# A change to a kernel

A Trainium2 kernel in raw Bass. Each change is traced through the code before it is run; then its result is given, and at the end why.

## The inputs

From the reference program:

~~~python
kernel_name = 'mk_vit_tower_cls_d2_tok_img1024_r4_6027a5'
~~~

The reference program's inputs, by name, type and shape:

~~~text
x: float32 [16, 64, 256, 4]
cls_tok: float32 [1, 1, 256]
L0_tok_Wq_w: float32 [64, 64]
L0_tok_Wq_b: float32 [64]
L0_tok_Wk_w: float32 [64, 64]
L0_tok_Wk_b: float32 [64]
L0_tok_Wv_w: float32 [64, 64]
L0_tok_Wv_b: float32 [64]
L0_tok_w_bias: float32 [256, 256]
L0_tok_out_w: float32 [256, 256]
L0_tok_out_b: float32 [256]
L0_tok_ln_g: float32 [256]
L0_tok_ln_b: float32 [256]
L0_tok_local_mask: bool [256, 256]
L0_attn_W_k: float32 [256, 256]
L0_attn_W_v: float32 [256, 256]
L0_attn_W_q: float32 [256, 256]
L0_ffn_gate_w: float32 [8, 256]
L0_ffn_gate_b: float32 [8]
L0_ffn_w1: float32 [8, 256, 1024]
L0_ffn_b1: float32 [8, 1024]
L0_ffn_w3: float32 [8, 256, 1024]
L0_ffn_b3: float32 [8, 1024]
L0_ffn_w2: float32 [8, 512, 256]
L0_ffn_b2: float32 [8, 256]
L0_ffn_sw1: float32 [256, 1024]
L0_ffn_sb1: float32 [1024]
L0_ffn_sw3: float32 [256, 1024]
L0_ffn_sb3: float32 [1024]
L0_ffn_sw2: float32 [512, 256]
L0_ffn_sb2: float32 [256]
L1_attn_W_Q: float32 [256, 256]
L1_attn_W_K: float32 [256, 256]
L1_attn_W_V: float32 [256, 256]
L1_attn_W_O: float32 [256, 256]
L1_ffn_w_gate: float32 [1024, 256]
L1_ffn_w_up: float32 [1024, 256]
L1_ffn_w_down: float32 [256, 1024]
~~~

## The kernel

This version passes the check below. Parts that the changes do not touch are left out, as marked.

~~~python
from contextlib import ExitStack
import concourse.bass as bass
from concourse import mybir
P = 128
D = 256
NB = 16
L = 256
C = 64
HT = 4
NT = 2 * NB + 2
CLS = 2 * NB
EPS = 1e-5
E = 8
I = 512
MT = 256
ROUTED = 2 * NB * (L + 1) // MT + E
# ... lines 17 to 19 left out
MAGIC = 1.5 * 2 ** 23
F32 = mybir.dt.float32
BF16 = mybir.dt.bfloat16
I32 = mybir.dt.int32
U8 = mybir.dt.uint8
U32 = mybir.dt.uint32
F32R = mybir.dt.float32r
# ... lines 27 to 32 stand in the diff
    def round(self, n):
        assert self.k in (0, self.per), (self.k, self.per)
        self.base, self.k = n * self.per, 0
    def then_wait(self, instruction, passed=None):
        instruction.then_inc(self.sem, 1)
        self.k += 1
        value = self.base + self.k
        if passed:
            if not isinstance(value, int):
                value = self.engine.to_reg(value)
            self.engine.wait_ge(*passed)
        self.engine.wait_ge(self.sem, value)
class Memory:
    def __init__(self, nc, stack, prefix):
        self.nc, self.stack, self.prefix = nc, stack, prefix
    def sb(self, name, shape, dt=F32):
        return self.stack.enter_context(self.nc.sbuf_tensor(self.prefix + name, shape, dt))
    def ps(self, name, shape, dt=F32):
        return self.stack.enter_context(self.nc.psum_tensor(self.prefix + name, shape, dt))
    def sem(self, name):
        return self.nc.alloc_semaphore(self.prefix + name)
def over(ap, axis, count):
    a = ap.unsqueeze(axis)
    shape = list(a.shape)
    shape[axis] = count
    return a.broadcast_to(shape)
def tokenizer(nc, H, args):
    with ExitStack() as stack:
        m = Memory(nc, stack, "tok_")
        wqkv = m.sb("wqkv", [C + 1, 3 * C])
# ... lines 63 to 70 left out
        xa = [m.sb(f"xa{b}", [C + 1, HT, L]) for b in range(2)]
# ... lines 72 to 79 left out
        stats = m.sb("stats", [P, 2, 6])
# ... lines 81 to 88 left out
        ps_h = m.ps("ps_h", [P, 2, D])
# ... lines 90 to 113 left out
        def exists(n):
            return not isinstance(n, int) or 0 <= n < NB
# ... lines 116 to 123 left out
        block = stack.enter_context(nc.Block())
        @block.sync
        def _(sp):
# ... lines 127 to 134 left out
            sp.dma_start(H[0:NB, CLS, :], args["cls_row"].partition_broadcast(NB)).then_inc(class_in, 16)
            def load_channels(n, b):
                if not isinstance(n, int) or n >= 2:
                    sp.wait_ge(qkv_done, n - 1)
                sp.dma_start(xa[b][:, :, :], args["tok_x"][bass.ds(n, 1)].rearrange(
                    "o c (h l) -> (o c) h l", h=HT)).then_inc(xa_in[b], 16)
            def load_residual(n, b):
                if not isinstance(n, int) or n >= 2:
                    sp.wait_ge(normed, n - 1)
                sp.dma_start(xr[b][:, :, :], args["tok_xr"][bass.ds(n, 1)].rearrange(
# ... lines 145 to 159 left out
        def _(pool):
            nc.gpsimd.memset(H[:, CLS:NT, :], 0.0).then_inc(zeroed, 1)
# ... lines 162 to 169 left out
            steps = Steps(pool, m.sem("pool_ln"), 2)
            with pool.Fori(0, NB // 2) as i:
                for b in range(2):
# ... lines 173 to 183 left out
                    nc.gpsimd.tensor_tensor(H[:, bass.ds(2 * n, 2), :], hn[b][:, :, :],
                                            over(shift[:, :], 1, 2), ALU.add).then_inc(h_written, 1)
        @block.tensor
        def _(pe):
            pe.wait_ge(weights_in, 7 * 16)
            def project(n, b):
                pe.wait_ge(xa_in[b], 8 * (n - b) + 16)
                if not isinstance(n, int) or n > 0:
                    pe.wait_ge(exps_done, n)
                    pe.wait_ge(mix_done, n)
                for s in range(2):
                    for h in range(HT):
                        last = nc.tensor.matmul(ps_qkv[:, s, h, 0:3 * C], xa[b][:, h, s * P:(s + 1) * P],
                                                wqkv[:, :], start=True, stop=True)
                last.then_inc(qkv_done, 1)
            def mixed(n):
                pe.wait_ge(mix_done, n + 1)
                if not isinstance(n, int) or n > 0:
# ... lines 202 to 214 left out
            def put_out(n):
                pe.wait_ge(yT_copied, n + 1)
                if not isinstance(n, int) or n > 0:
                    pe.wait_ge(var_done, n)
                for s in range(2):
                    for c in range(2):
                        last = nc.tensor.matmul(ps_h[:, s, :], yT[:, c, s * P:(s + 1) * P], outw[:, c, :],
# ... lines 222 to 237 left out
        def _(act):
            act.wait_ge(mask_steps, 2)
            nc.scalar.activation(ew[:, :, :], ew[:, :, :], ACT.Exp).then_inc(ew_ready, 1)
            def exps(n, b):
                act.wait_ge(qkv_done, n + 1)
                if not isinstance(n, int) or n > 0:
                    act.wait_ge(nd_done, n)
                for s in range(2):
                    nc.scalar.activation(mix[:, s, 1, :].rearrange("p (h c) -> p h c", h=HT),
                                         ps_qkv[:, s, :, C:2 * C], ACT.Exp)
                    last = nc.scalar.activation(eq[b][:, s, :].rearrange("p (h c) -> p h c", h=HT),
                                                ps_qkv[:, s, :, 0:C], ACT.Exp, scale=-1.0)
                last.then_inc(exps_done, 1)
            def copy(n):
                act.wait_ge(yT_done, n + 1)
                nc.scalar.activation(yT[:, :, :], ps_yT[:, :, :], ACT.Copy).then_inc(yT_copied, 1)
            def turn(n, b):
                if exists(n - 1):
                    copy(n - 1)
                if exists(n + 1):
                    exps(n + 1, 1 - b)
            exps(0, 0)
            all_turns(act, turn)
        @block.vector
        def _(dve):
# ... lines 263 to 266 left out
            y_chain = Steps(dve, y_steps, 2)
            norm_chain = Steps(dve, norm_steps, 2)
            def weigh(n):
                dve.wait_ge(exps_done, n + 1)
                for s in range(2):
                    last = nc.vector.tensor_tensor(
                        mix[:, s, 0, :].rearrange("p (h c) -> p h c", h=HT), ps_qkv[:, s, :, 2 * C:3 * C],
# ... lines 274 to 282 left out
            def moments(n, b):
# ... lines 284 to 286 left out
                norm_chain.then_wait(nc.vector.tensor_tensor(hres[:, :, :], ps_h[:, :, :], xr[b][:, :, :], ALU.add))
# ... lines 288 to 310 left out
def recurrence(nc, H, xs, args):
# ... lines 312 to 315 left out
    with ExitStack() as stack:
# ... lines 317 to 322 left out
        stats = m.sb("stats", [P, 2, 6])
# ... lines 324 to 334 left out
        S = m.sb("S", [P, U, BW, BW])
# ... lines 336 to 354 left out
        consts = m.sem("consts")
# ... lines 356 to 379 left out
        def exists(n, last=NB - 1):
            return not isinstance(n, int) or 0 <= n <= last
# ... lines 382 to 389 left out
        block = stack.enter_context(nc.Block())
        @block.sync
        def _(sp):
            sp.dma_start(w[:, :, :], args["rec_w"].rearrange("(c p) n -> p c n", p=P)).then_inc(weights_in, 16)
            sp.wait_ge(row_copied, 1)
            sp.dma_start(row_dram.unsqueeze(0), row[:, :]).then_inc(row_out, 16)
            sp.wait_ge(row_out, 16)
            sp.wait_ge(consts, 6)
            for b in range(2):
                sp.dma_start(kvq[b][0:NBLK, :, U - 1, :],
                             row_dram.rearrange("(c b j) -> b c j", c=3, j=BW)).then_inc(row_in, 16)
            sp.wait_ge(zero_ready, 1)
            xs_v = xs[0:ROUTED * MT, :].rearrange("(p g r) d -> g p (r d)", p=P, r=8)
            chunks = ROUTED * MT // P // 8
            with sp.Fori(0, chunks) as g:
                sp.dma_start(xs_v[bass.ds(g, 1)].rearrange("o p d -> (o p) d"), zero_rows[:, :])\
                    .then_inc(xs_zeroed, 16)
            sp.wait_ge(out_done, NB + 2)
            sp.dma_start(ocls_dram.rearrange("n (b j) -> b n j", j=BW), ocls[:, :, :]).then_inc(ocls_out, 16)
            sp.wait_ge(ocls_out, 16)
            sp.dma_start(ocls_rows[:, :], ocls_dram).then_inc(ocls_in, 16)
            sp.wait_ge(ocls_in, 16)
            sp.wait_ge(xs_zeroed, 16 * chunks)
        @block.gpsimd
        def _(pool):
            pool.sem_inc(out_done, 2)
            nc.gpsimd.memset(mhalf[:, :], -0.5).then_inc(consts, 1)
            nc.gpsimd.memset(eps[:, :], EPS).then_inc(consts, 1)
            nc.gpsimd.memset(half[:, :], 0.5).then_inc(consts, 1)
            nc.gpsimd.memset(ident[:, :], 0.0).then_inc(consts, 1)
            for b in range(2):
                nc.gpsimd.memset(kvq[b][:, :, U - 1, :], 0.0).then_inc(consts, 1)
            pool.wait_ge(consts, 6)
# ... lines 423 to 425 left out
            rstd_steps = Steps(pool, m.sem("pool_rstd"), 1)
            out_steps = Steps(pool, m.sem("pool_out"), 4)
# ... lines 428 to 435 left out
            def gate(n, b):
# ... lines 437 to 445 left out
                nc.gpsimd.tensor_copy(ocls[:, bass.ds(n, 1), :], o[0:NBLK, U - 1:U, :]).then_inc(out_done, 1)
# ... lines 447 to 462 left out
        def _(pe):
# ... lines 464 to 515 left out
        def _(act):
            def copy_xT(k):
                act.wait_ge(xT_done, k + 1)
                nc.scalar.activation(xT[:, :, :], ps_xT[:, :, :], ACT.Copy).then_inc(xT_copied, 1)
# ... lines 520 to 534 left out
            def read_out(n, b, g):
# ... lines 536 to 541 left out
                nc.scalar.activation(sq[b][:, lo:hi], sums, ACT.Copy).then_inc(gate_done[g], 1)
# ... lines 543 to 559 left out
            nc.scalar.activation(row[:, :].rearrange("p (c d) -> p c d", c=3), ps_kvq[0:1, 0, :, :],
                                 ACT.Copy).then_inc(row_copied, 1)
# ... lines 562 to 568 left out
        def _(dve):
            stat_steps = Steps(dve, m.sem("dve_stat"), 1)
            cls_squared = m.sem("dve_cls_squared")
            kn_steps = Steps(dve, m.sem("dve_kn"), 3)
            change_steps = [Steps(dve, m.sem(f"dve_change{g}"), 2) for g in range(2)]
# ... lines 574 to 603 left out
            def change(n, b, g):
# ... lines 605 to 610 left out
                steps.then_wait(nc.vector.tensor_tensor(delta[:, lo:hi], kvq[b][:, 1, lo:hi], sk, ALU.subtract))
# ... lines 612 to 645 left out
            dve.wait_ge(consts, 3)
# ... lines 647 to 656 left out
def route(nc, H, xn, place, share, whose, shared_w, args):
    with ExitStack() as stack:
# ... lines 659 to 671 left out
        stats = m.sb("stats", [P, 2, 6])
# ... lines 673 to 696 left out
        consts = m.sem("consts")
# ... lines 698 to 711 left out
        def exists(k):
            return not isinstance(k, int) or k < PAIRS
# ... lines 714 to 720 left out
        block = stack.enter_context(nc.Block())
        @block.sync
        def _(sp):
            sp.dma_start(gw[:, :, :], args["gate_wT"].rearrange("(c p) e -> p c e", p=P)).then_inc(consts_in, 16)
            sp.dma_start(gb[:, :], args["gate_b"].partition_broadcast(P)).then_inc(consts_in, 16)
            sp.dma_start(earlier[:, :], args["earlier"]).then_inc(consts_in, 16)
            sp.dma_start(first_wins[:, :], args["first_wins"].partition_broadcast(P)).then_inc(consts_in, 16)
            sp.dma_start(is_token[:, :], args["is_token"]).then_inc(consts_in, 16)
            sp.dma_start(tile_no[:, :], args["tile_no"].partition_broadcast(P)).then_inc(consts_in, 16)
            sp.dma_start(shared_w[:, :], args["experts"][E]).then_inc(shared_w_in, 16)
            sp.wait_ge(shared_w_in, 16)
        @block.gpsimd
        def _(pool):
            nc.gpsimd.memset(mhalf[:, :], -0.5).then_inc(consts, 1)
            nc.gpsimd.memset(eps[:, :], EPS).then_inc(consts, 1)
            nc.gpsimd.memset(ones[:, :], 1.0).then_inc(consts, 1)
            nc.gpsimd.memset(one_row[:, :], 1.0).then_inc(consts, 1)
            nc.gpsimd.memset(ident[:, :], 0.0).then_inc(consts, 1)
            pool.wait_ge(consts, 5)
            nc.gpsimd.affine_select(out=ident[:, :], in_=ident[:, :], compare_op=ALU.not_equal, fill=1.0,
                                    base=0, pattern=[[-1, P]], channel_multiplier=1).then_inc(ident_done, 1)
            steps = Steps(pool, m.sem("pool_rstd"), 1)
            with pool.Fori(0, PAIRS) as k:
                steps.round(k)
                pool.wait_ge(var_done, k + 1)
                steps.then_wait(nc.gpsimd.tensor_tensor(rstd[:, :], mv[:, :, 1], eps[:, :], ALU.add))
                nc.gpsimd.tensor_tensor(rstd[:, :], rstd[:, :], mhalf[:, :], ALU.pow).then_inc(rstd_done, 1)
        @block.tensor
        def _(pe):
# ... lines 750 to 777 left out
        def _(act):
            def copy_x(k, b):
                act.wait_ge(xn_done, k + 1)
                nc.scalar.activation(xn[:, bass.ds(2 * k, 2), :], xp[b][:, :, :], ACT.Copy)
                act.wait_ge(xT_done, k + 1)
                if not isinstance(k, int) or k >= 2:
                    act.wait_ge(lg_done, k - 1)
                nc.scalar.activation(xT[b][:, :, :], ps_xT[:, :, :], ACT.Copy).then_inc(xT_copied, 1)
            def turn(k, b):
                if exists(k + 1):
                    copy_x(k + 1, 1 - b)
            copy_x(0, 0)
            all_turns(act, turn)
            act.wait_ge(less_max, 1)
            nc.scalar.activation(scores[:, :, :], scores[:, :, :], ACT.Exp).then_inc(exp_done, 1)
        @block.vector
        def _(dve):
            stat_steps = Steps(dve, m.sem("dve_stat"), 1)
# ... lines 796 to 813 left out
            def turn(k, b):
# ... lines 815 to 819 left out
                nc.vector.tensor_copy(logits[:, bass.ds(2 * k, 2), :], ps_lg[:, :, :]).then_inc(lg_copied, 1)
# ... lines 821 to 825 left out
            one = Steps(dve, m.sem("dve_route"), 100)
# ... lines 827 to 880 left out
def experts(nc, H, xn, xs, ys, place, share, whose, shared_w, args):
# ... lines 882 to 920 left out
    with ExitStack() as stack:
# ... lines 922 to 944 left out
        w_in = [m.sem(f"w_in{u}") for u in range(2)]
# ... lines 946 to 954 left out
        down_done = m.sem("down_done")
# ... lines 956 to 961 left out
        block = stack.enter_context(nc.Block())
        @block.sync
        def _(sp):
            sp.dma_start(b2[2][:, :], args["experts_b2"][E:E + 1, :].broadcast_to([P, D])).then_inc(shared_b2_in, 16)
            def load(before, t, after):
                if t.shared:
                    return
                first = isinstance(t.g, int) and t.g == 0
                e = sp.value_load(whose[0:1, bass.ds(t.row, 1)], min_val=0, max_val=E - 1)
                sp.wait_ge(xT_done, t.n - 1)
                sp.dma_start(xrow[t.b][:, :, :], xs_v[bass.ds(t.row, 1)].rearrange("o p s d -> (o p) s d"))\
                    .then_inc(x_in[t.b], 16)
                if not first:
                    sp.wait_ge(down_done, t.n - t.gap + 1)
                sp.dma_start(wt[t.w][:, :], args["experts"][bass.ds(e, 1)].rearrange("o p n -> (o p) n"))\
                    .then_inc(w_in[t.w], 16)
                if not first:
                    sp.wait_ge(y_copied, t.n - t.gap + 2)
                sp.dma_start(b2[t.w][:, :], args["experts_b2"][bass.ds(e, 1), :].broadcast_to([P, D]))\
                    .then_inc(w_in[t.w], 16)
            sp.wait_ge(rows_out, 16 * 2 * TOKEN_TILES)
            all_tiles(sp, load)
        @block.gpsimd
        def _(pool):
            zeroed = m.sem("zeroed")
            nc.gpsimd.memset(ident[:, :], 0.0).then_inc(zeroed, 1)
            pool.wait_ge(zeroed, 1)
            nc.gpsimd.affine_select(out=ident[:, :], in_=ident[:, :], compare_op=ALU.not_equal, fill=1.0,
                                    base=0, pattern=[[-1, P]], channel_multiplier=1).then_inc(ident_done, 1)
            for t in range(TOKEN_TILES):
                n = P if t < CLS else NB
                for k in range(2):
                    pool.indirect_dma_start(
                        out=xs, out_offset=bass.IndirectOffsetOnAxis(ap=place[k][0:n, t, :], axis=0),
                        in_=xn[0:n, t, :], in_offset=None).then_inc(rows_out, 16)
            for b in range(2):
                pool.wait_ge(y_out[b], 16 * (GROUPS + 1))
            for t in range(TOKEN_TILES):
                n = P if t < CLS else NB
                if t >= RING:
                    pool.wait_ge(added, t - RING + 1)
                for k in range(2):
                    pool.indirect_dma_start(
                        out=routed[0:n, t % RING, k, :], out_offset=None, in_=ys,
                        in_offset=bass.IndirectOffsetOnAxis(ap=place[k][0:n, t, :], axis=0))\
                        .then_inc(gathered[t % RING], 16)
        @block.tensor
        def _(pe):
# ... lines 1010 to 1019 left out
            def up(t, h, first):
                if h == 0:
                    if not t.shared:
                        pe.wait_ge(w_in[t.w], 32 * t.g + 32)
# ... lines 1024 to 1033 left out
            def down(t):
# ... lines 1035 to 1040 left out
                last.then_inc(down_done, 1)
# ... lines 1042 to 1055 left out
        def _(act):
            def copy(t):
                act.wait_ge(xT_done, t.n + 1)
                nc.scalar.activation(xT[t.b][:, :, :], ps_xT[:, :, :], ACT.Copy).then_inc(xT_copied, 1)
            def chunk(t, h, first):
# ... lines 1061 to 1064 left out
                for k in range(2):
                    last = nc.scalar.activation(x3[:, k, :], ps_up[h % 2][:, 1, k, :], ACT.Identity,
                                                bias=b13[t.w][:, h, 1, k:k + 1])
                last.then_inc(x3_done, 1)
                act.wait_ge(half_gate, q + 1)
                nc.scalar.activation(th[:, :], glc[:, 0, :], ACT.Tanh, scale=1.702).then_inc(th_done, 1)
            def store(t):
                act.wait_ge(y_copied, t.n + 2)
                act.dma_start(ys_v[bass.ds(t.row, 1)].rearrange("o p s d -> (o p) s d"), yrow[t.b][:, :, :])\
                    .then_inc(y_out[t.b], 16)
            def take(t):
                nc.scalar.activation(xrow[t.b][:, :, :], xn[:, bass.ds(2 * t.i, 2), :], ACT.Copy).then_inc(x_taken, 1)
# ... lines 1077 to 1091 left out
        def _(dve):
            head_steps = Steps(dve, m.sem("dve_head"), 1)
            tail_steps = Steps(dve, m.sem("dve_tail"), 1)
# ... lines 1095 to 1115 left out
            def copy_y(t):
                dve.wait_ge(down_done, t.n + 1)
# ... lines 1118 to 1152 left out
def queries_keys_values(nc, H, qkv, class_keys, vcls, args):
    G = AH // 2
    with ExitStack() as stack:
# ... lines 1156 to 1162 left out
        stats = m.sb("stats", [P, 2, 6])
# ... lines 1164 to 1175 left out
        consts = m.sem("consts")
# ... lines 1177 to 1193 left out
        def exists(k, last=PAIRS - 1):
            return not isinstance(k, int) or k <= last
# ... lines 1196 to 1202 left out
        block = stack.enter_context(nc.Block())
        @block.sync
        def _(sp):
            sp.dma_start(w[:, :, :], args["att_w"].rearrange("(c p) n -> p c n", p=P)).then_inc(consts_in, 16)
            sp.dma_start(cos[:, :, :], args["rope_cos"].rearrange("(s p) j -> p s j", p=P)).then_inc(consts_in, 16)
            sp.dma_start(sin[:, :, :], args["rope_sin"].rearrange("(s p) j -> p s j", p=P)).then_inc(consts_in, 16)
            sp.wait_ge(v_copied, PAIRS + 2)
            sp.dma_start(vcls, qkv[0:NB, CLS, 2 * D:3 * D]).then_inc(vcls_out, 16)
            sp.wait_ge(vcls_out, 16)
        @block.gpsimd
        def _(pool):
            pool.sem_inc(added, 1)
            nc.gpsimd.memset(mhalf[:, :], -0.5).then_inc(consts, 1)
            nc.gpsimd.memset(eps[:, :], EPS).then_inc(consts, 1)
            nc.gpsimd.memset(ident[:, :], 0.0).then_inc(consts, 1)
            pool.wait_ge(consts, 3)
# ... lines 1219 to 1222 left out
            steps = Steps(pool, m.sem("pool_rstd"), 1)
# ... lines 1224 to 1241 left out
        def _(pe):
# ... lines 1243 to 1275 left out
        def _(act):
            act.sem_inc(v_copied, 2)
            def copy_x(k, b):
# ... lines 1279 to 1281 left out
                nc.scalar.activation(xT[b][:, :, :], ps_xT[:, :, :], ACT.Copy).then_inc(xT_copied, 1)
# ... lines 1283 to 1303 left out
        def _(dve):
            stat_steps = Steps(dve, m.sem("dve_stat"), 1)
# ... lines 1306 to 1350 left out
            nc.vector.tensor_tensor(kpad[:, :, DH:2 * DH], ps_qk[0][:, 0, 1, :].rearrange("p (h j) -> p h j", h=AH),
                                    kpad[:, :, 0:DH], ALU.subtract).then_inc(kpad_done, 1)
def attention(nc, qkv, class_keys, vcls, args):
    R = AH // 2
    QK = 0.25
    K = 3 * DH
    with ExitStack() as stack:
# ... lines 1358 to 1403 left out
        def exists(n):
            return not isinstance(n, int) or n < NB
        block = stack.enter_context(nc.Block())
        @block.sync
        def _(sp):
            sp.dma_start(vc[:, :], vcls[0:1, :].broadcast_to([P, D])).then_inc(vc_in, 16)
            with sp.Fori(1, NB) as n:
                sp.wait_ge(o_read, n + 1)
                sp.dma_start(vc[:, :], vcls[bass.ds(n, 1), :].broadcast_to([P, D])).then_inc(vc_in, 16)
        @block.gpsimd
        def _(pool):
# ... lines 1415 to 1425 left out
            steps = Steps(pool, m.sem("pool_high"), 1)
            def split(n, r, first):
                if not first:
                    pool.wait_ge(turned, R * n + r - 1)
                tiles = bass.ds(2 * n, 2)
# ... lines 1431 to 1438 left out
                for a in range(2):
# ... lines 1440 to 1442 left out
                    last = nc.gpsimd.tensor_tensor(to[:, a, :, :, slot * DH:(slot + 1) * DH], x,
                                                   to[:, a, :, :, 0:DH], ALU.subtract)
# ... lines 1445 to 1451 left out
        def _(pe):
# ... lines 1453 to 1460 left out
            def class_scores(n, nb):
                pe.wait_ge(qk_copied, R * n + R + 1)
                pe.wait_ge(pT_copied, R * n + 1)
                for s in range(2):
                    for g in range(R):
                        last = nc.tensor.matmul(ps_c[:, s, 2 * g:2 * g + 2], qkT[nb][:, g, 0, s, :],
                                                class_keys[:, g, :, bass.ds(n, 1)].bitcast(F32R),
# ... lines 1468 to 1493 left out
            def values(n, r):
# ... lines 1495 to 1497 left out
                for hh in range(2):
                    h = 2 * r + hh
                    p = pT[r % 2]
                    v = [qkv[:, bass.ds(2 * n + s, 1), 2 * D + h * DH:2 * D + (h + 1) * DH] for s in range(2)]
# ... lines 1502 to 1521 left out
        def _(act):
            act.sem_inc(exp_done, 2)
            act.sem_inc(qk_copied, 1)
            def copy_qk(n, nb, r):
                act.wait_ge(turned, R * n + r + 1)
                nc.scalar.activation(qkT[nb][:, r], ps_n[:, :, :, :], ACT.Copy).then_inc(qk_copied, 1)
            def sequence(n, nb):
                for r in range(R):
                    act.wait_ge(nmx_done, R * n + r + 1)
                    if not isinstance(n, int) or n > 0 or r >= 2:
                        act.wait_ge(pT_done, R * n + r + 1)
                    for hh in range(2):
                        h = 2 * r + hh
                        nc.scalar.activation(pr[r % 2][:, hh, 0:P], ps_s[r % 2][:, hh, 0:P], ACT.Exp,
                                             bias=nmx[:, h, 0:1], scale=QK, accum_out=weights[nb][:, 0, h:h + 1])
                        last = nc.scalar.activation(pr[r % 2][:, hh, P:3 * P], ps_s[r % 2][:, hh, P:3 * P], ACT.Exp,
                                                    bias=nmx[:, h, 1:2], scale=QK,
# ... lines 1539 to 1543 left out
                nc.scalar.activation(pc[:, :, :], pc[:, :, :], ACT.Exp, scale=QK).then_inc(pc_done, 1)
# ... lines 1545 to 1549 left out
        def _(dve):
            mx_steps = Steps(dve, m.sem("dve_mx"), 2)
            out_steps = Steps(dve, m.sem("dve_out"), 1)
# ... lines 1553 to 1564 left out
            def copy_pT(n, r):
# ... lines 1566 to 1568 left out
                elif not isinstance(n, int) or n > 0:
                    dve.wait_ge(pv_done, R * n)
                nc.vector.tensor_copy(pT[r % 2][:, :, :], ps_t[:, :, 0:3 * P]).then_inc(pT_copied, 1)
            def finish(n, nb):
                out_steps.round(n)
                dve.wait_ge(pc_done, n + 1)
                dve.wait_ge(vc_in, 16 * n + 16)
                nc.vector.tensor_tensor(o[:, :, :, :], over(pc[:, :, :], 3, DH),
                                        over(vc[:, :].rearrange("p (h j) -> p h j", h=AH), 1, 2), ALU.mult)
                out_steps.then_wait(nc.vector.tensor_tensor(den[:, :, :], weights[nb][:, :, :], pc[:, :, :], ALU.add))
                nc.vector.reciprocal(den[:, :, :], den[:, :, :])
                dve.wait_ge(pv_done, R * n + R)
                nc.vector.tensor_tensor(o[:, :, :, :], o[:, :, :, :], ps_v[:, :, :, :], ALU.add).then_inc(o_read, 1)
                dve.wait_ge(o_read, n + 2)
                nc.vector.tensor_tensor(
                    qkv[:, bass.ds(2 * n, 2), 0:D].rearrange("p s (h j) -> p s h j", h=AH), o[:, :, :, :],
                    over(den[:, :, :], 3, DH), ALU.mult).then_inc(o_done, 1)
            def sequence(n, nb, first=False):
# ... lines 1587 to 1590 left out
                for r in range(R):
                    if r + 1 < R:
                        maxima(n, r + 1)
                    else:
                        dve.wait_ge(nmx_done, R * n + R)
                        nc.vector.tensor_tensor(pc[:, :, :], sc[:, :, :], mx[:, :, :].rearrange("p h q -> p q h"),
                                                ALU.subtract).then_inc(sc_less, 1)
                    if r == 0 and not first:
                        finish(n - 1, 1 - nb)
# ... lines 1600 to 1605 left out
            finish(NB - 1, 1)
def bitlinear_ffn(nc, H, att, args, out):
    F = 1024
    FC = F // P
    HALF = F // 2
    T = CLS + 1
    with ExitStack() as stack:
        m = Memory(nc, stack, "ff_")
# ... lines 1614 to 1619 left out
        wf = m.sb("wf", [P, 2, 2 * F])
        wdf = m.sb("wdf", [P, FC, D])
        wq = m.sb("wq", [P, 2, 2 * F], BF16)
        wdq = m.sb("wdq", [P, FC, D], BF16)
        sums = m.sb("sums", [P, 3])
        wscale = m.sb("wscale", [P, 3])
        winv = m.sb("winv", [P, 3])
        ao = [m.sb(f"ao{b}", [P, D]) for b in range(2)]
        aoT = m.sb("aoT", [P, 2, P])
        stats = m.sb("stats", [P, 6])
        mv = m.sb("mv", [P, 2])
        rstd = m.sb("rstd", [P, 1])
        xn = m.sb("xn", [P, D])
        xr = m.sb("xr", [P, D])
        xq = m.sb("xq", [P, D], BF16)
# ... lines 1635 to 1642 stand in the diff
        zqT = m.sb("zqT", [P, FC, P], BF16)
        zmax = m.sb("zmax", [P, 1])
        zscale = m.sb("zscale", [P, 1])
        zmul = m.sb("zmul", [P, 1])
        down_scale = [m.sb(f"down_scale{b}", [P, 1]) for b in range(2)]
        res = [m.sb(f"res{b}", [P, D]) for b in range(2)]
        ps_gu = m.ps("ps_gu", [P, 2, 2, HALF])
        ps_tr = m.ps("ps_tr", [P, 4, P])
        ps_aoT = ps_tr[:, 0:2, :]
        ps_xqT = ps_tr[:, 2, :].bitcast(BF16).rearrange("p (c t) -> p c t", c=2)
        ps_h = m.ps("ps_h", [P, D])
# ... lines 1654 to 1659 stand in the diff
        total_done = m.sem("total_done")
        wq_done = m.sem("wq_done")
        ao_copied = m.sem("ao_copied")
        aoT_done = m.sem("aoT_done")
        aoT_copied = m.sem("aoT_copied")
# ... lines 1665 to 1671 left out
        silu_done = m.sem("silu_done")
        gu_read = m.sem("gu_read")
        zr_done = m.sem("zr_done")
        zq_done = m.sem("zq_done")
# ... lines 1676 to 1681 stand in the diff
            return not isinstance(t, int) or 0 <= t < T
        def all_turns(engine, turn):
            turn(0, 0)
            pairs = (T - 4) // 2
            with engine.Fori(0, pairs) as i:
                turn(2 * i + 1, 1)
                turn(2 * i + 2, 0)
            for t in range(2 * pairs + 1, T + 1):
                turn(t, t % 2)
# ... lines 1691 to 1698 stand in the diff
            with sp.Fori(0, NB) as i:
                for b in range(2):
                    sp.wait_ge(res_done, 2 * i + b + 1)
                    sp.dma_start(out[bass.ds(i, 1), 1 + b * P:1 + (b + 1) * P, :].rearrange("o p d -> (o p) d"),
                                 res[b][:, :]).then_inc(stored[b], 16)
            sp.wait_ge(res_done, 2 * NB + 1)
            sp.dma_start(out[:, 0, :], res[0][0:NB, :]).then_inc(stored[0], 16)
            sp.wait_ge(stored[0], 16 * (NB + 2))
            sp.wait_ge(stored[1], 16 * (NB + 1))
        @block.gpsimd
        def _(pool):
            nc.gpsimd.memset(mhalf[:, :], -0.5).then_inc(consts, 1)
            nc.gpsimd.memset(eps[:, :], EPS).then_inc(consts, 1)
            nc.gpsimd.memset(ones[:, :], 1.0).then_inc(consts, 1)
            nc.gpsimd.memset(ident[:, :], 0.0).then_inc(consts, 1)
            pool.wait_ge(consts, 4)
# ... lines 1715 to 1718 left out
            steps = Steps(pool, m.sem("pool_rstd"), 1)
            def take(t, b):
                if not isinstance(t, int) or t >= 2:
                    pool.wait_ge(aoT_done, t - 1)
                nc.gpsimd.tensor_copy(ao[b][:, :], att[:, bass.ds(t, 1), 0:D]).then_inc(ao_copied, 1)
            def root(t):
                steps.round(t)
# ... lines 1726 to 1734 stand in the diff
                take(t, t % 2)
            for t in range(2):
                root(t)
            all_turns(pool, turn)
        @block.tensor
        def _(pe):
# ... lines 1741 to 1749 stand in the diff
                    last = nc.tensor.transpose(ps_aoT[:, c, :], ao[b][:, c * P:(c + 1) * P], ident[:, :])
                last.then_inc(aoT_done, 1)
            def project(t):
                pe.wait_ge(aoT_copied, t + 1)
                for c in range(2):
                    last = nc.tensor.matmul(ps_h[:, :], aoT[:, c, :], wo[:, c, :], start=c == 0, stop=c == 1)
                last.then_inc(h_done, 1)
            def turn_x(t):
                pe.wait_ge(xq_done, t + 1)
                pe.wait_ge(aoT_copied, t + 2 if not isinstance(t, int) else max(3, min(t + 2, T)))
# ... lines 1760 to 1762 left out
            def up(t, half):
                if half == 0:
                    pe.wait_ge(xqT_copied, t + 1)
                if not isinstance(t, int) or t > 0:
                    pe.wait_ge(gu_read, 2 * t - 1 + half)
                for k in range(2):
                    for c in range(2):
                        cols = slice(k * F + half * HALF, k * F + (half + 1) * HALF)
                        last = nc.tensor.matmul(ps_gu[:, half, k, :], xqT[:, c, :], wq[:, c, cols],
# ... lines 1772 to 1778 left out
            def down(t):
                pe.wait_ge(zqT_copied, t + 1)
                for c in range(FC):
                    last = nc.tensor.matmul(ps_d[:, :], zqT[:, c, :], wdq[:, c, :], start=c == 0, stop=c == FC - 1)
                last.then_inc(down_done, 1)
            def turn(t, b):
                if exists(t + 2):
                    pe.wait_ge(var_done, t + 2)
                    project(t + 2)
                if exists(t - 1):
                    turn_z(t - 1)
                if exists(t + 1):
# ... lines 1791 to 1797 stand in the diff
                    up(t + 1, 1)
                if exists(t + 3):
                    turn_ao(t + 3, 1 - b)
            turn_ao(0, 0)
# ... lines 1802 to 1811 left out
        def _(act):
            def copy_ao(t):
                act.wait_ge(aoT_done, t + 1)
                nc.scalar.activation(aoT[:, :, :], ps_aoT, ACT.Copy).then_inc(aoT_copied, 1)
            def copy_x(t):
                act.wait_ge(xqT_done, t + 1)
                nc.scalar.activation(xqT[:, :, :], ps_xqT, ACT.Copy).then_inc(xqT_copied, 1)
# ... lines 1819 to 1836 stand in the diff
                if exists(t):
# ... lines 1838 to 1843 stand in the diff
            gate(0, 0, 0)
            gate(0, 0, 1)
            all_turns(act, turn)
        @block.vector
        def _(dve):
# ... lines 1849 to 1883 stand in the diff
                go = round_steps.then_wait
                dve.wait_ge(rstd_done, t + 1)
                go(v.tensor_scalar(xn[:, :], H[:, bass.ds(t, 1), :], mv[:, 0:1], rstd[:, :],
                                   ALU.subtract, ALU.mult))
                go(v.tensor_reduce(amax[:, :], xn[:, :], axis=AX.X, op=ALU.max, apply_absolute_value=True))
# ... lines 1889 to 1896 stand in the diff
                v.tensor_scalar(xq[:, :], xr[:, :], MAGIC, None, ALU.subtract).then_inc(xq_done, 1)
            def multiply(t, b):
                z_steps.round(t)
                go = z_steps.then_wait
                for half in range(2):
                    cols = slice(half * HALF, (half + 1) * HALF)
                    dve.wait_ge(silu_done, 2 * t + half + 1)
                    v.tensor_tensor(z[b][:, cols], silu[:, cols], ps_gu[:, half, 1, :], ALU.mult)\
# ... lines 1905 to 1922 stand in the diff
                if exists(t):
# ... lines 1924 to 1935 stand in the diff
        xs = nc.dram_tensor("xs_dram", (ROUTED * MT, D), F32).ap()
        ys = nc.dram_tensor("ys_dram", (ROUTED * MT, D), F32).ap()
        vcls = nc.dram_tensor("vcls_dram", (NB, D), F32).ap()
        with nc.cleanup_on_exit():
            tokenizer(nc, H, args)
            recurrence(nc, H, xs, args)
        with nc.cleanup_on_exit(), ExitStack() as moe:
            place = [moe.enter_context(nc.sbuf_tensor(f"place{k}", [P, NT, 1], U32)) for k in range(2)]
            share = [moe.enter_context(nc.sbuf_tensor(f"share{k}", [P, NT], F32)) for k in range(2)]
            whose = moe.enter_context(nc.sbuf_tensor("whose", [1, ROUTED], I32))
            xn = moe.enter_context(nc.sbuf_tensor("xn", [P, NT, D], F32))
# ... lines 1947 to 1952 stand in the diff
            queries_keys_values(nc, H, qkv, class_keys, vcls, args)
            attention(nc, qkv, class_keys, vcls, args)
            bitlinear_ffn(nc, H, qkv, args, out)
def expert_rows(np, a):
    def up(w, sw):
        w = np.concatenate([w, sw[None]])
        return w.reshape(E + 1, 2, P, I, 2).transpose(0, 2, 1, 4, 3)
    def bias(b, sb):
        b = np.concatenate([b, sb[None]])
        return b.reshape(E + 1, I // P, P, 2).transpose(0, 2, 1, 3)
    w13 = np.stack([up(a["L0_ffn_w1"], a["L0_ffn_sw1"]), up(a["L0_ffn_w3"], a["L0_ffn_sw3"])], axis=3)
    w2 = np.concatenate([a["L0_ffn_w2"], a["L0_ffn_sw2"][None]]).reshape(E + 1, I // P, P, D).transpose(0, 2, 1, 3)
    b13 = np.stack([bias(a["L0_ffn_b1"], a["L0_ffn_sb1"]), bias(a["L0_ffn_b3"], a["L0_ffn_sb3"])], axis=3)
    return np.concatenate([w13.reshape(E + 1, P, -1), w2.reshape(E + 1, P, -1), b13.reshape(E + 1, P, -1)], axis=2)
def kernel(**inputs):
# ... lines 1968 to 1974 left out
    laid = {
        "tok_x": np.concatenate([x.transpose(0, 1, 3, 2).reshape(NB, C, HT * L),
# ... lines 1977 to 1988 left out
        "ffn_gu": np.concatenate([a["L1_ffn_w_gate"].T, a["L1_ffn_w_up"].T], axis=1),
        "ffn_down": a["L1_ffn_w_down"].T,
# ... lines 1991 to 1995 left out
        "first_wins": np.arange(E, 0, -1, dtype=np.float32),
        "is_token": np.concatenate([np.ones((P, CLS), np.float32), (np.arange(P)[:, None] < NB).astype(np.float32),
# ... lines 1998 to 2002 left out
    arrays, args = {}, {}
    for name, v in laid.items():
        arrays[name + "_dram"] = np.ascontiguousarray(v)
        args[name] = nc.dram_tensor(name + "_dram", v.shape, mybir.dt.from_np(v.dtype), kind="ExternalInput").ap()
# ... lines 2007 to 2010 left out
~~~

## The check

Each version is built for the chip and then run in the instruction-level simulator with its race detector on. The run must end, and the outputs must be finite and agree with the reference within bounds. A version can fail by a data race, a semaphore race, a deadlock, NaN or inf, wrong values, a read of memory that it has not written, or a refusal by the build. The simulator fills memory that was never written with NaN and refuses most reads of bytes that still belong to an earlier tile.

## Change 1, to the kernel above

~~~diff
--- before.py
+++ after.py
@@ -27,6 +27,7 @@
 ALU = mybir.AluOpType
 ACT = mybir.ActivationFunctionType
 AX = mybir.AxisListType
+LAST = "E"
 class Steps:
     def __init__(self, engine, sem, per):
         self.engine, self.sem, self.per, self.base, self.k = engine, sem, per, 0, 0
@@ -1635,8 +1636,8 @@
         xqT = m.sb("xqT", [P, 2, P], BF16)
         amax = m.sb("amax", [P, 1])
         ascale = m.sb("ascale", [P, 1])
-        gate_scale = [m.sb(f"gate_scale{b}", [P, 1]) for b in range(2)]
-        up_scale = [m.sb(f"up_scale{b}", [P, 1]) for b in range(2)]
+        scales = [m.sb(f"scales{b}", [P, 2]) for b in range(2)]
+        gate_scale, up_scale = ([x[:, k:k + 1] for x in scales] for k in range(2))
         silu = m.sb("silu", [P, F])
         z = [m.sb(f"z{b}", [P, F]) for b in range(2)]
         zq = m.sb("zq", [P, F], BF16)
@@ -1654,6 +1655,8 @@
         ps_d = m.ps("ps_d", [P, D])
         ps_zqT = m.ps("ps_zqT", [P, FC, P], BF16)
         w_in = m.sem("w_in")
+        part_in = [m.sem(f"part_in{k}") for k in range(3)]
+        part_rounded = m.sem("part_rounded")
         consts = m.sem("consts")
         ident_done = m.sem("ident_done")
         sums_done = m.sem("sums_done")
@@ -1676,6 +1679,7 @@
         zqT_done = m.sem("zqT_done")
         zqT_copied = m.sem("zqT_copied")
         down_done = m.sem("down_done")
+        scaled = m.sem("scaled")
         res_done = m.sem("res_done")
         stored = [m.sem(f"stored{b}") for b in range(2)]
         def exists(t):
@@ -1691,8 +1695,10 @@
         block = stack.enter_context(nc.Block())
         @block.sync
         def _(sp):
-            sp.dma_start(wf[:, :, :], args["ffn_gu"].rearrange("(c p) n -> p c n", p=P)).then_inc(w_in, 16)
-            sp.dma_start(wdf[:, :, :], args["ffn_down"].rearrange("(c p) n -> p c n", p=P)).then_inc(w_in, 16)
+            gate_up = args["ffn_gu"].rearrange("(c p) n -> p c n", p=P)
+            for k in range(2):
+                sp.dma_start(wf[:, :, k * F:(k + 1) * F], gate_up[:, :, k * F:(k + 1) * F]).then_inc(part_in[k], 16)
+            sp.dma_start(wdf[:, :, :], args["ffn_down"].rearrange("(c p) n -> p c n", p=P)).then_inc(part_in[2], 16)
             sp.dma_start(wo[:, :, :], args["att_wo"].rearrange("(c p) n -> p c n", p=P)).then_inc(w_in, 16)
             for b in range(2):
                 sp.sem_inc(stored[b], 16)
@@ -1726,9 +1732,17 @@
                 pool.wait_ge(var_done, t + 1)
                 steps.then_wait(nc.gpsimd.tensor_tensor(rstd[:, :], mv[:, 1:2], eps[:, :], ALU.add))
                 nc.gpsimd.tensor_tensor(rstd[:, :], rstd[:, :], mhalf[:, :], ALU.pow).then_inc(rstd_done, 1)
+            def finish(t, b):
+                count = t + 1 if isinstance(t, int) else pool.to_reg(t + 1)
+                pool.wait_ge(consts, 4)
+                pool.wait_ge(scaled, count)
+                nc.gpsimd.tensor_tensor(res[b][:, :], res[b][:, :], H[:, bass.ds(t, 1), :], ALU.add)\
+                    .then_inc(res_done, 1)
             def turn(t, b):
                 if exists(t + 3):
                     take(t + 3, 1 - b)
+                if exists(t - 1):
+                    finish(t - 1, 1 - b)
                 if exists(t + 2):
                     root(t + 2)
             for t in range(3):
@@ -1741,9 +1755,9 @@
             pe.wait_ge(consts, 4)
             pe.wait_ge(sums_done, 1)
             nc.tensor.matmul(ps_aoT[:, 0, 0:3], ones[:, :], sums[:, :], start=True, stop=True).then_inc(total_done, 1)
-            pe.wait_ge(wq_done, 1)
+            pe.wait_ge(wq_done, 3)
             pe.wait_ge(ident_done, 2)
-            pe.wait_ge(w_in, 3 * 16)
+            pe.wait_ge(w_in, 16)
             def turn_ao(t, b):
                 pe.wait_ge(ao_copied, t + 1)
                 for c in range(2):
@@ -1791,7 +1805,7 @@
                     turn_x(t + 1)
                 if exists(t - 1):
                     if not isinstance(t, int) or t > 1:
-                        pe.wait_ge(res_done, t - 1)
+                        pe.wait_ge(scaled, t - 1)
                     down(t - 1)
                 if exists(t + 1):
                     up(t + 1, 0)
@@ -1819,18 +1833,24 @@
             def gate(t, b, half):
                 act.wait_ge(gu_done, 2 * t + half + 1)
                 nc.scalar.activation(silu[:, half * HALF:(half + 1) * HALF], ps_gu[:, half, 0, :], ACT.Silu,
-                                     scale=gate_scale[b][:, :]).then_inc(silu_done, 1)
+                                     scale=gate_scale[b]).then_inc(silu_done, 1)
             def round_z(t, b):
                 act.wait_ge(zr_done, t + 1)
                 nc.scalar.activation(zq[:, :], z[b][:, :], ACT.Copy, bias=-MAGIC).then_inc(zq_done, 1)
             def copy_z(t):
                 act.wait_ge(zqT_done, t + 1)
                 nc.scalar.activation(zqT[:, :, :], ps_zqT[:, :, :], ACT.Copy).then_inc(zqT_copied, 1)
+            def scale_down(t, b):
+                act.wait_ge(down_done, t + 1)
+                act.wait_ge(stored[b], 16 * (t // 2 + 1) if isinstance(t, int) else 8 * (t - b) + 16)
+                nc.scalar.activation(res[b][:, :], ps_d[:, :], ACT.Copy, scale=down_scale[b][:, :])\
+                    .then_inc(scaled, 1)
             def turn(t, b):
                 if exists(t + 1):
                     copy_x(t + 1)
                 if exists(t - 1):
                     copy_z(t - 1)
+                    scale_down(t - 1, 1 - b)
                 if exists(t + 1):
                     gate(t + 1, 1 - b, 0)
                     gate(t + 1, 1 - b, 1)
@@ -1838,6 +1858,11 @@
                     round_z(t, b)
                 if exists(t + 3):
                     copy_ao(t + 3)
+            parts = [wf[:, :, 0:F], wf[:, :, F:2 * F], wdf[:, :, :]]
+            rounded = [wq[:, :, 0:F], wq[:, :, F:2 * F], wdq[:, :, :]]
+            for k in range(3):
+                act.wait_ge(part_rounded, k + 1)
+                nc.scalar.activation(rounded[k], parts[k], ACT.Copy, bias=-MAGIC).then_inc(wq_done, 1)
             for t in range(3):
                 copy_ao(t)
             copy_x(0)
@@ -1849,35 +1874,29 @@
             v = nc.vector
             setup = Steps(dve, m.sem("dve_setup"), 100)
             go = setup.then_wait
-            dve.wait_ge(w_in, 3 * 16)
             parts = [wf[:, :, 0:F], wf[:, :, F:2 * F], wdf[:, :, :]]
-            rounded = [wq[:, :, 0:F], wq[:, :, F:2 * F], wdq[:, :, :]]
             for k, part in enumerate(parts):
+                dve.wait_ge(part_in[k], 16)
                 last = v.tensor_reduce(sums[:, k:k + 1], part, axis=AX.XY, op=ALU.add, apply_absolute_value=True)
             last.then_inc(sums_done, 1)
+            dve.wait_ge(w_in, 16)
             dve.wait_ge(total_done, 1)
             go(v.tensor_scalar(winv[:, :], ps_aoT[:, 0, 0:3], 1.0 / (F * D), 1e-5, ALU.mult, ALU.max))
             go(v.reciprocal(wscale[:, :], winv[:, :]))
             go(v.reciprocal(winv[:, :], wscale[:, :]))
             for k, part in enumerate(parts):
-                last = v.tensor_scalar(part, part, wscale[:, k:k + 1], MAGIC, ALU.mult, ALU.add)
-            go(last)
-            for k, part in enumerate(parts):
-                last = v.tensor_scalar(part, part, MAGIC - 1, MAGIC + 1, ALU.max, ALU.min)
-            go(last)
-            for k, part in enumerate(parts):
-                last = v.tensor_scalar(rounded[k], part, MAGIC, None, ALU.subtract)
-            last.then_inc(wq_done, 1)
+                go(v.tensor_scalar(part, part, wscale[:, k:k + 1], MAGIC, ALU.mult, ALU.add))
+                v.tensor_scalar(part, part, MAGIC - 1, MAGIC + 1, ALU.max, ALU.min).then_inc(part_rounded, 1)
             add_steps = Steps(dve, m.sem("dve_add"), 2)
             round_steps = Steps(dve, m.sem("dve_round"), 6)
-            z_steps = Steps(dve, m.sem("dve_z"), 6)
+            z_steps = Steps(dve, m.sem("dve_z"), 5)
             def add_projection(t):
                 add_steps.round(t)
                 go = add_steps.then_wait
                 h = H[:, bass.ds(t, 1), :]
                 dve.wait_ge(h_done, t + 1)
-                go(v.tensor_tensor(h, ps_h[:, :], h, ALU.add), (w_in, 3 * 16))
-                go(v.bn_stats(stats[:, :], h), (w_in, 3 * 16))
+                go(v.tensor_tensor(h, ps_h[:, :], h, ALU.add), (w_in, 16))
+                go(v.bn_stats(stats[:, :], h), (w_in, 16))
                 v.bn_aggr(mv[:, :], stats[:, :]).then_inc(var_done, 1)
             def round_x(t, b):
                 round_steps.round(t)
@@ -1889,8 +1908,7 @@
                 go(v.tensor_scalar(amax[:, :], amax[:, :], 1e-5, 1.0 / 127.0, ALU.max, ALU.mult))
                 go(v.reciprocal(ascale[:, :], amax[:, :]))
                 go(v.tensor_scalar(xr[:, :], xn[:, :], ascale[:, :], MAGIC, ALU.mult, ALU.add))
-                v.tensor_scalar(gate_scale[b][:, :], amax[:, :], winv[:, 0:1], None, ALU.mult)
-                v.tensor_scalar(up_scale[b][:, :], amax[:, :], winv[:, 1:2], None, ALU.mult)
+                v.tensor_scalar(scales[b][:, :], winv[:, 0:2], amax[:, :], None, ALU.mult)
                 go(v.tensor_scalar(xr[:, :], xr[:, :], MAGIC - 128, MAGIC + 127, ALU.max, ALU.min))
                 if not isinstance(t, int) or t > 0:
                     dve.wait_ge(xqT_done, t)
@@ -1905,18 +1923,13 @@
                         .then_inc(gu_read, 1)
                 dve.wait_ge(gu_read, 2 * t + 2)
                 go(v.tensor_reduce(zmax[:, :], z[b][:, :], axis=AX.X, op=ALU.max, apply_absolute_value=True))
-                go(v.tensor_scalar(zmax[:, :], zmax[:, :], up_scale[b][:, :], 1e-5, ALU.mult, ALU.max))
+                go(v.tensor_scalar(zmax[:, :], zmax[:, :], up_scale[b], 1e-5, ALU.mult, ALU.max))
                 go(v.reciprocal(zscale[:, :], zmax[:, :]))
-                go(v.tensor_scalar(zmul[:, :], zscale[:, :], up_scale[b][:, :], 127.0, ALU.mult, ALU.mult))
+                go(v.tensor_scalar(zmul[:, :], zscale[:, :], up_scale[b], 127.0, ALU.mult, ALU.mult))
+                v.tensor_scalar(down_scale[b][:, :], zmax[:, :], winv[:, 2:3], 1.0 / 127.0, ALU.mult, ALU.mult)
                 go(v.tensor_scalar(z[b][:, :], z[b][:, :], zmul[:, :], MAGIC, ALU.mult, ALU.add))
                 v.tensor_scalar(z[b][:, :], z[b][:, :], MAGIC - 128, MAGIC + 127, ALU.max, ALU.min)\
                     .then_inc(zr_done, 1)
-                go(v.tensor_scalar(down_scale[b][:, :], zmax[:, :], winv[:, 2:3], 1.0 / 127.0, ALU.mult, ALU.mult))
-            def finish(t, b):
-                dve.wait_ge(down_done, t + 1)
-                dve.wait_ge(stored[b], 16 * (t // 2 + 1) if isinstance(t, int) else 8 * (t - b) + 16)
-                v.scalar_tensor_tensor(res[b][:, :], ps_d[:, :], down_scale[b][:, :], H[:, bass.ds(t, 1), :],
-                                       ALU.mult, ALU.add).then_inc(res_done, 1)
             def turn(t, b):
                 if exists(t + 1):
                     round_x(t + 1, 1 - b)
@@ -1924,12 +1937,21 @@
                     multiply(t, b)
                 if exists(t + 2):
                     add_projection(t + 2)
-                if exists(t - 1):
-                    finish(t - 1, 1 - b)
             add_projection(0)
             round_x(0, 0)
             add_projection(1)
             all_turns(dve, turn)
+def store(nc, H, out):
+    with ExitStack() as stack:
+        stored = nc.alloc_semaphore("dump_stored")
+        block = stack.enter_context(nc.Block())
+        @block.sync
+        def _(sp):
+            for s in range(2):
+                sp.dma_start(out[:, 1 + s * P:1 + (s + 1) * P, :].rearrange("n p d -> p n d"),
+                             H[:, s:2 * NB:2, :]).then_inc(stored, 16)
+            sp.dma_start(out[:, 0, :], H[0:NB, CLS, :]).then_inc(stored, 16)
+            sp.wait_ge(stored, 48)
 def build(nc, args, out):
     with ExitStack() as stack:
         H = stack.enter_context(nc.sbuf_tensor("H", [P, NT, D], F32))
@@ -1947,6 +1969,9 @@
             shared_w = moe.enter_context(nc.sbuf_tensor("shared_w", [P, EXPERT_COLS], F32))
             route(nc, H, xn, place, share, whose, shared_w, args)
             experts(nc, H, xn, xs, ys, place, share, whose, shared_w, args)
+        if LAST == "C":
+            store(nc, H, out)
+            return
         with ExitStack() as att:
             qkv = att.enter_context(nc.sbuf_tensor("qkv", [P, NT, 3 * D], F32))
             class_keys = att.enter_context(nc.sbuf_tensor("class_keys", [P, AH // 2, 2, NB], F32))
~~~

### Trace

1. Hunks in order.
 - `LAST = "E"` is a module constant.
 - `gate_scale`/`up_scale` become column views of `scales{b}` [P, 2].
 - New semaphores: `part_in[0..2]`, `part_rounded`, `scaled`.
 - SP splits the `wf` load in two by column range. `wf` and `wdf` now count on `part_in`, and `w_in` is left to `wo`.
 - Pool gains `finish`, which adds `H` into `res` in place. PE waits `wq_done` 3 and `w_in` 16, and guards `ps_d` with `scaled`.
 - ACT gains `scale_down` (`ps_d` to `res`) and the last rounding of the weights into `wq`/`wdq`.
 - DVE: setup is reordered, `z_steps` goes from 6 to 5, the two scale writes merge, the `down_scale` write moves earlier, and `finish` is removed.
 - `store` is added behind `LAST == "C"`.

2. `LAST` and `store`. `LAST` is "E", so the `return` after `store` is never taken. The FFN still runs and writes `out`.

3. Is every weight byte loaded before its first read? `part_in[0]`, `part_in[1]` and `part_in[2]` each receive one DMA of 16. DVE does `dve.wait_ge(part_in[k], 16)` before reducing part k. Parts 0 and 1 are columns 0:1024 and 1024:2048 for both c, and the two DMA destinations are the same ranges, so they are disjoint. `wo` alone increments `w_in`, and PE's `pe.wait_ge(w_in, 16)` precedes `project`. All printed waits on 48 became 16.

4. Setup cycle? DVE reduces the three parts and raises `sums_done`. PE waits `consts` 4 and `sums_done` 1, then issues the ones matmul and raises `total_done`. DVE continues through `winv`, `wscale`, `winv`, each under `go`. For k = 0, 1, 2 it multiplies, waits, clamps and raises `part_rounded` to k+1. ACT waits k+1, writes `rounded[k]` and raises `wq_done` to k+1; PE needs 3. ACT enters `copy_ao(0)` only afterwards, and PE's `turn_ao(0)` also comes after `wq_done` 3, so nobody waits backwards. The transposes overwrite `ps_aoT` only after DVE has read the totals.

5. While ACT reads part 0, DVE writes part 1. Is that an overlap? The element sets interleave over c but share no byte. The values are MAGIC-1, MAGIC or MAGIC+1, and adding -MAGIC in fp32 gives exactly -1, 0 or 1, which bf16 holds.

6. `Steps` counts. `round_x` calls `go` on xn, amax reduce, amax scale, reciprocal, xr, and xr clamp: 6. `multiply` calls it on reduce, zmax, reciprocal, zmul, and z: 5, equal to the new `z_steps`. `add_projection` has 2. The assertion in `round` holds.

7. Merged scale: `scales[b]` = `winv[:, 0:2]` times the pointer scalar `amax`, giving columns amax*winv0 and amax*winv1 as before. `amax` was waited on by its `go`; `winv` was waited on in setup. The generator unpacks into two lists of [P, 1] APs, so `gate_scale[b]` without a further slice is an AP. ACT's `gate(t)` reads it after `gu_done`, which follows `xq_done`, which is raised after this write. The rewrite by `round_x(t+2)` in DVE turn t+1 comes after `multiply(t)` waited `silu_done` 2t+2.

8. Is `down_scale[b]` still safe now that ACT reads it? The write precedes the z step and `zr_done`. From there the printed order is `round_z`, then `zq_done`, then the z transposes (the body of `turn_z` is left out), `zqT_copied`, `down`, `down_done`, `scale_down`. For reuse, `multiply(t)` waits `silu_done` from `gate(t)`, issued in ACT turn t-1 after `scale_down(t-2)`. The Trainium skill states that ScalarE's queue is strict FIFO, so the older reader is done. The write's inputs `zmax` and `winv` are complete.

9. `ps_d`: `down(t-1)` waits `scaled` >= t-1 when t > 1, that is, `scale_down(t-2)` complete. At t = 2 it waits 1, raised by `scale_down(0)` in ACT turn 1. `scale_down(t-1)` waits `down_done` t. Reader and writer alternate on that bank.
 Might `ps_d` share a bank with `ps_h`, which DVE reads at the same time? The PSUM tensors printed in this phase are 8, 2, 1, 1 and 2 KiB; one per bank-aligned slot also fits, at 4+1+1+1+1 = 8 banks. In the passing version DVE's read of `ps_h` in `add_projection(t+2)` was already unordered against PE's `down(t-1)` into `ps_d`. That would have collided in a shared bank, so separate banks are indicated.

10. `res[b]` passes ACT write, Pool in-place add, SP DMA. Pool waits `scaled` >= t+1. SP waits `res_done` >= t+1. The next ACT write of the slot waits `stored[b]`.
 - t = 0 and 1: needs 16, the initial `sem_inc`.
 - t = 2: needs 32, the first DMA of slot 0.
 - Loop turn 2i+1: `scale_down(2i, 0)` waits 16i+16. Turn 2i+2 does the same for slot 1.
 - t = 32: needs 16*17 = 272, which is 16 plus 16 DMAs.
 The final wait is 16*18 = 288, and `res_done` reaches 33 through `finish(32)` in turn 33.
 Only one DMA per `stored[b]` is in flight, since the next needs the next `scale_down`.

11. Pool's `finish` operands are SBUF only (`res`, `H`), so the ban on PSUM for GpSimd is respected. `H` tile t was written by `add_projection(t)`, whose chain precedes `scaled` t+1; DVE meanwhile writes tile t+3 at most, a different slice. The wait on `consts` 4 is already satisfied. ACT's `Copy` with a [P, 1] pointer scale fits the ACTIVATE form `func(scale*in+bias)`, which takes per-partition pointers; whether the builder limits Copy further, the Trainium skill does not say.

12. Steady-state cycle? At turn t Pool stops in `finish(t-1)` before `root(t+2)`. It needs `scaled` t, from ACT after `copy_x(t+1)` and `copy_z(t-1)`. PE reaches `down(t-1)` after `project(t+2)` (`var_done` t+2, from DVE turn t-1), `turn_z(t-1)`, and `turn_x(t+1)` (`xq_done` t+2). DVE's `round_x(t+1)` needs `rstd_done` t+2, from Pool's `root(t+1)` in turn t-1. `turn_x` also needs `aoT_copied` t+3, from ACT turn t-1. Everything needed lies in earlier turns or earlier on its own queue. `gate(t+1)` needs `up(t+1)`, which needs `gu_read` from `multiply(t)`, fed by `gate(t)` in turn t-1. The chain progresses.

13. Waits lost with DVE's `finish`: `down_done` and `stored`. Does DVE rely on them elsewhere? `z[b]` reuse is ordered by `silu_done` after `round_z(t-2)` on ACT. `mv` is rewritten after `rstd_done`; `rstd` after `var_done`. `zqT` is rewritten after `zqT_done`, which is behind `down(t-2)` on PE, whose matmuls complete in order. None needs the removed waits.

14. Forecast: no fault was followed to a failure. The riskiest new access is ACT's read of `down_scale[b]` while DVE later rewrites it, closed by `dve.wait_ge(silu_done, 2 * t + half + 1)`. The arithmetic is the same scale followed by an add. A pass is expected, with a small residue for builder rules on Copy with a pointer scale.

Verdict before the run: it passes the check (chance of passing: 83 in 100).

### Result

The version passed the check.

## Why change 1 passed

A near version failed with a data race:

~~~text
RaceCondition: Single-core race (core 0)
READ(ff_down_scale1) without proper synchronization with prior op WRITE(ff_down_scale1) which is DVE instruction #3814, but this READ is only synchronized with DVE instructions through #3813.
Prior Instruction I-11245 : DVE TensorScalarPtr out=[dt.float32@ff_down_scale1_set:[[1, 128], [1, 1]]] in=[dt.float32@ff_zmax_set:[[1, 128], [1, 1]], dt.float32@ff_winv_set+2:[[3, 128], [1, 1]], 0.007874015748031496] op0=AluOpType.mult reverse0=False op1=AluOpType.mult reverse1=False apply_transpose=False is_tensor_scalar_addr=False is_scalar_tensor_tensor=False is_tensor_tensor_scan=False negate_second_output=False  update:S[ff_dve_z]++1
[cut]
~~~

From that version to this one:

~~~diff
--- before.py
+++ after.py
@@ -1890,5 +1890,5 @@
             add_steps = Steps(dve, m.sem("dve_add"), 2)
             round_steps = Steps(dve, m.sem("dve_round"), 6)
-            z_steps = Steps(dve, m.sem("dve_z"), 6)
+            z_steps = Steps(dve, m.sem("dve_z"), 5)
             def add_projection(t):
                 add_steps.round(t)
@@ -1927,8 +1927,8 @@
                 go(v.reciprocal(zscale[:, :], zmax[:, :]))
                 go(v.tensor_scalar(zmul[:, :], zscale[:, :], up_scale[b], 127.0, ALU.mult, ALU.mult))
+                v.tensor_scalar(down_scale[b][:, :], zmax[:, :], winv[:, 2:3], 1.0 / 127.0, ALU.mult, ALU.mult)
                 go(v.tensor_scalar(z[b][:, :], z[b][:, :], zmul[:, :], MAGIC, ALU.mult, ALU.add))
                 v.tensor_scalar(z[b][:, :], z[b][:, :], MAGIC - 128, MAGIC + 127, ALU.max, ALU.min)\
                     .then_inc(zr_done, 1)
-                go(v.tensor_scalar(down_scale[b][:, :], zmax[:, :], winv[:, 2:3], 1.0 / 127.0, ALU.mult, ALU.mult))
             def turn(t, b):
                 if exists(t + 1):
~~~

The weakest place is `down_scale[b]`, which DVE writes and ACT now reads in `scale_down`. No semaphore names that write. It is carried by the chain that starts at `zr_done`, so the write must be issued before the instruction that raises `zr_done`.

Here `v.tensor_scalar(down_scale[b][:, :], ...)` stands before the z multiply, whose `go` waits, and before the clamp with `.then_inc(zr_done, 1)`. From there run `round_z`, `zq_done`, PE, `down_done` and `act.wait_ge(down_done, t + 1)`. The body of `turn_z` is not printed.

In the near version the write followed the clamp and raised only `ff_dve_z`, which DVE alone waits on. The message says so: the write of `ff_down_scale1` is #3814, and the READ is synchronized only through #3813. That is likely the clamp; the reader is cut off and is likely `scale_down`.

The deciding rule comes from message and code: a wait covers DVE work only through the instruction whose increment it saw. Before the change, DVE itself read `down_scale` in `finish`, behind the write's own `go`; moving the reader to ACT removed that cover. `z_steps` is 5 because the moved write dropped its `go`. What the near version would read on a chip: not run.

The trace in hindsight. The forecast was right. Step 8 decided it, with the order write, `zr_done`, `down_done`, `scale_down`, and with reuse closed by `silu_done`.

Step 12 is false in "Everything needed lies in earlier turns or earlier on its own queue". `xq_done` t+2 comes from `round_x(t+1)` in DVE's turn t, and `down_done` t comes from PE's turn t. The `gu_read` that `up(t+1)` needs is likewise raised by `multiply(t)` in DVE's turn t. Progress holds because the same-turn links form no cycle.

Steps 8 and 13 rest on the unprinted body of `turn_z`. Step 9's separate banks were inferred from the passing version. The result settles, for the builder and simulator, step 11's doubt about `ACT.Copy` with a [P, 1] pointer scale.

To carry over. When a reader moves from the writing engine to another, check that every value it reads is written before the instruction whose increment starts the reader's wait chain; a step semaphore that only the writer waits on does not cover it.
